# A change to a kernel

A Trainium2 kernel in raw Bass. Each change is traced through the code before it is run; then its result is given, and at the end why.

## The inputs

From the reference program:

~~~python
kernel_name = 'mk_adj_resnorm_d1_adj_r2_4123bd'
_drawn_inputs = setup_inputs
def setup_inputs(seed: int=0):
    np.random.seed(seed)
    _w = jnp.asarray
    def _rec_inputs():
        import jax
        import jax.numpy as jnp
        _gk = jax.random.key(seed)
        x = 7.22e-05 + 1 * jax.random.normal(jax.random.fold_in(_gk, 1), (64, 128, 128), jnp.float32)
        _w = (1.0 + jnp.arange(128, dtype=jnp.float32)) ** (-0.5)
        _w = _w / _w.mean()
        _pij = jnp.clip(0.015625 * _w[:, None] * _w[None, :], 0.0, 1.0)
        _a = jax.random.uniform(jax.random.fold_in(_gk, 2), (64, 128, 128)) < _pij
        _af = _a.astype(jnp.float32)
        adj = _af
        _nm = jnp.ones((64, 128), dtype=bool)
        nodemask = jnp.where(_nm, 1.0, 0.0).astype(jnp.float32)
        return (x, adj, nodemask)
    x, adj, nodemask = _rec_inputs()
    def _L0_gnn_setup():
        import jax, jax.numpy as jnp
        import numpy as np
        B, N, D, C, L = (64, 256, 128, 128, 5)
        EDGE_P = 0.02
        def _gru_cell(m, h, w_ih, w_hh, b_ih, b_hh):
            gi = m @ w_ih.T + b_ih
            gh = h @ w_hh.T + b_hh
            i_r, i_z, i_n = jnp.split(gi, 3, axis=-1)
            h_r, h_z, h_n = jnp.split(gh, 3, axis=-1)
            r = jax.nn.sigmoid(i_r + h_r)
            z = jax.nn.sigmoid(i_z + h_z)
            n = jnp.tanh(i_n + r * h_n)
            return (1.0 - z) * n + z * h
        key = jax.random.key(seed)
        ks = jax.random.split(key, 8)
        x = jax.random.normal(ks[0], (B, N, D), dtype=jnp.float32)
        adj = (jax.random.uniform(ks[1], (B, N, N)) < EDGE_P).astype(jnp.float32)
        mask = jnp.ones((B, N), dtype=jnp.float32)
        s = 1.0 / np.sqrt(C).astype(np.float32)
        weight = jax.random.uniform(ks[2], (L, C, C), minval=-s, maxval=s, dtype=jnp.float32)
        w_ih = jax.random.uniform(ks[3], (3 * C, C), minval=-s, maxval=s, dtype=jnp.float32)
        w_hh = jax.random.uniform(ks[4], (3 * C, C), minval=-s, maxval=s, dtype=jnp.float32)
        b_ih = jax.random.uniform(ks[5], (3 * C,), minval=-s, maxval=s, dtype=jnp.float32)
        b_hh = jax.random.uniform(ks[6], (3 * C,), minval=-s, maxval=s, dtype=jnp.float32)
        return dict(x=x, adj=adj, mask=mask, weight=weight, w_ih=w_ih, w_hh=w_hh, b_ih=b_ih, b_hh=b_hh)
    _L0_gnn_all = _L0_gnn_setup()
    _L0_gnn_in = {k: v for k, v in _L0_gnn_all.items() if k in ('weight', 'w_ih', 'w_hh', 'b_ih', 'b_hh')}
    del _L0_gnn_all
    return {'x': x, 'adj': adj, 'nodemask': nodemask, 'L0_gnn_weight': _L0_gnn_in['weight'], 'L0_gnn_w_ih': _L0_gnn_in['w_ih'], 'L0_gnn_w_hh': _L0_gnn_in['w_hh'], 'L0_gnn_b_ih': _L0_gnn_in['b_ih'], 'L0_gnn_b_hh': _L0_gnn_in['b_hh']}
def setup_inputs(seed=0):
    import zlib
    import numpy as np
    out = dict(_drawn_inputs(seed))
    spreads = {}
    factors = {}
    for name, (base, spread) in spreads.items():
        noise = np.random.default_rng([zlib.crc32(name.encode()), seed]).standard_normal(out[name].shape)
        drawn = base * np.exp(spread * noise) if base else spread * noise
        out[name] = jnp.asarray(drawn.astype(out[name].dtype))
    for name, factor in factors.items():
        out[name] = (out[name] * factor).astype(out[name].dtype)
    return out
~~~

## The kernel

This version passes the check below. Parts that the changes do not touch are left out, as marked.

~~~python
import concourse.bass as bass
from concourse import mybir
from contextlib import ExitStack
def gated_graph_layers(
    nc: bass.Bass,
    x: bass.AP,
    xT: bass.AP,
    adj: bass.AP,
    weightT: bass.AP,
    w_T: bass.AP,
    columns: bass.AP,
    out: bass.AP,
):
    fp32 = mybir.dt.float32
    fp16 = mybir.dt.float16
    i32 = mybir.dt.int32
    ALU = mybir.AluOpType
    ACT = mybir.ActivationFunctionType
    AX = mybir.AxisListType
    RMAX = bass.bass_isa.ReduceOp.max
    ds = bass.ds
    GRAPHS, N, C = x.shape
    LAYERS = weightT.shape[0]
    GATES = 3
    PER_TILE = 4
    W = PER_TILE * N
    TILES = 4
    GROUPS = GRAPHS // (PER_TILE * TILES)
    STEPS = LAYERS * TILES
    LAST = LAYERS - 1
    PAD = TILES
    LN_EPS = 1e-5
    GR, GZ, GN = 0, 1, 2
    EXP_ONE = float(1 << 23)
    TOP = 14
    PEAK = TILES + 5
    PEAK_ALL = PEAK + 1
    SCALES_IN = PEAK + 3
    START = PEAK + 4
    NORM = TILES + 5
    STORE = NORM + 2
    RELOAD = 3
    NORM_DVE, NORM_ACT, NORM_POOL = (0, 1), (2,), (3,)
    LEAD = 2 * TILES
    def after(base, step):
        return base + (step + 1 + LEAD)
    def after_tile(group, t):
        return group * TILES + (t + 1 + LEAD)
    def tile_slots(first):
        return range(first, first + 2 * TILES, 2)
    def layer(step):
        return (step % STEPS) // TILES
    ctx = ExitStack()
    with ctx:
        def sb(name, shape, dt=fp32):
            return ctx.enter_context(nc.sbuf_tensor(name, shape, dt))
        def ps(name):
            return ctx.enter_context(nc.psum_tensor(name, [128, W], fp32))
        def sem(name):
            return ctx.enter_context(nc.semaphore(name))
# ... lines 61 to 63 left out
        BIH, BHH, MASKS = 0, GATES, 2 * GATES
        columns_sb = sb("columns_sb", [128, MASKS + GRAPHS + TILES * PER_TILE])
        bias_rz = sb("bias_rz", [128, 2])
        whh_hi = sb("whh_hi", [128, GATES * C], fp16)
        whh_lo = sb("whh_lo", [128, GATES * C], fp16)
        u_hi = [sb(f"u_hi{l}", [128, GATES * C], fp16) for l in range(LAYERS)]
        u_lo = [sb(f"u_lo{l}", [128, GATES * C], fp16) for l in range(LAYERS)]
        ident = sb("ident", [128, 128])
        w_peak = sb("w_peak", [128, 3])
        w_peaks = sb("w_peaks", [128, 3])
        w_bound = sb("w_bound", [128, 1])
        w_exp = sb("w_exp", [128, 1], i32)
        omega = sb("omega", [128, 1])
        omega_u = sb("omega_u", [128, 1])
        w_cols = sb("w_cols", [128, 2])
        nodes = sb("nodes", [128, (PAD + GROUPS * TILES) * W])
        xT_sb = [sb(f"xT_sb{t}", [128, W + 1]) for t in range(TILES)]
        adj_sb = [sb(f"adj_sb{t}", [128, W]) for t in range(TILES)]
        A = [sb(f"A{t}", [128, W], fp16) for t in range(TILES)]
        NEG, SIG, BHN, INV, OUT, MSK = 0, 1, 2, 3, 4, 5
        next_scale = sb("next_scale", [128, TILES, MSK + PER_TILE])
        scale = [sb(f"scale{t}", [128, MSK + PER_TILE]) for t in range(TILES)]
        peak = sb("peak", [128, TILES])
        peaks = sb("peaks", [128, TILES])
# ... lines 88 to 101 left out
        COLS = TILES * PER_TILE
# ... lines 103 to 112 left out
        P_hn, P_r, P_in, P_z = ps("P_hn"), ps("P_r"), ps("P_in"), ps("P_z")
        P_agg = [ps("P_agg0"), ps("P_agg1")]
        P_T = [ps("P_T0"), ps("P_T1")]
        fold_bank = [P_hn, P_in, P_z, P_T[0], P_T[1]]
        s_w, s_weight, s_columns = sem("s_w"), sem("s_weight"), sem("s_columns")
        s_load = [sem(f"s_load{t}") for t in range(TILES)]
        s_adj = [sem(f"s_adj{t}") for t in range(TILES)]
        s_nodes = [sem(f"s_nodes{t}") for t in range(TILES)]
        s_stored = [sem(f"s_stored{t}") for t in range(TILES)]
        s_node = [sem(f"s_node{t}") for t in range(TILES)]
        s_fill, s_ident, s_zeroed, s_bias = sem("s_fill"), sem("s_ident"), sem("s_zeroed"), sem("s_bias")
        s_fold, s_wpeak, s_wpeaks, s_wchain, s_omega = sem("s_fold"), sem("s_wpeak"), sem("s_wpeaks"), sem("s_wchain"), sem("s_omega")
        s_whi, s_wlo, s_wcols = sem("s_whi"), sem("s_wlo"), sem("s_wcols")
        s_hn, s_r, s_in, s_z, s_agg = sem("s_hn"), sem("s_r"), sem("s_in"), sem("s_z"), sem("s_agg")
        s_rsig, s_zsig, s_ntanh, s_ghi = sem("s_rsig"), sem("s_zsig"), sem("s_ntanh"), sem("s_ghi")
        s_t, s_u, s_v, s_h, s_glo, s_hhi = sem("s_t"), sem("s_u"), sem("s_v"), sem("s_h"), sem("s_glo"), sem("s_hhi")
        s_e, s_hlo = sem("s_e"), sem("s_hlo")
        s_A, s_peak, s_peaks, s_schain, s_scale, s_start, s_live = (
            sem("s_A"), sem("s_peak"), sem("s_peaks"), sem("s_schain"), sem("s_scale"), sem("s_start"), sem("s_live"))
        s_T, s_unscaled, s_total, s_stats, s_norm = sem("s_T"), sem("s_unscaled"), sem("s_total"), sem("s_stats"), sem("s_norm")
        s_finished, s_norm_dve, s_norm_act = sem("s_finished"), sem("s_norm_dve"), sem("s_norm_act")
        s_chain, s_rstd = sem("s_chain"), sem("s_rstd")
        SCALES = 2
        def node_cols(tile):
            return ds((tile + PAD) * W, W)
        def gate(ap, g):
            return ap[:, g * C:(g + 1) * C]
        def graph(ap, b):
            return ap[:, b * N:(b + 1) * N]
        def hi(ap):
            return ap[:, 0:W]
        def lo(ap):
            return ap[:, W:2 * W]
        def column(ap, c):
            return ap[:, c:c + 1]
        def products(engine, group, t):
            tile = group * TILES + t
            engine.tensor_tensor(next_scale[:, t, BHN:OUT + 1:2], next_scale[:, t, SIG:INV + 1:2], w_cols[:, :], ALU.mult)
            engine.tensor_scalar(next_scale[:, t, MSK:MSK + PER_TILE], columns_sb[:, ds(tile * PER_TILE + MASKS, PER_TILE)],
                                 next_scale[:, t, INV:INV + 1], None, ALU.mult).then_inc(s_scale, 1)
        block = ctx.enter_context(nc.Block())
        @block.sync
        def _(sp):
            def load_state(group, t):
                g0 = group * (TILES * PER_TILE) + t * PER_TILE
                sp.dma_start(xT_sb[t][:, 0:W].rearrange("c (b n) -> c b n", b=PER_TILE),
                             xT[ds(g0, PER_TILE), :, :].rearrange("b c n -> c b n")).then_inc(s_load[t], 16)
            def load_adjacency(group, t):
                g0 = group * (TILES * PER_TILE) + t * PER_TILE
                sp.dma_start(adj_sb[t][:, :].rearrange("i (b j) -> i b j", b=PER_TILE),
                             adj[ds(g0, PER_TILE), :, :].rearrange("b i j -> i b j")).then_inc(s_adj[t], 16)
            def load_nodes(group, t):
                g0 = group * (TILES * PER_TILE) + t * PER_TILE
                sp.dma_start(nodes[:, node_cols(group * TILES + t)].rearrange("n (b c) -> n b c", b=PER_TILE),
                             x[ds(g0, PER_TILE), :, :].rearrange("b n c -> n b c")).then_inc(s_nodes[t], 16)
            def reload_tile(group, t):
                sp.wait_ge(s_h, after(group * STEPS, t))
                load_state(group + 1, t)
                load_adjacency(group + 1, t)
                load_nodes(group + 1, t)
            def store_tile(group, t, last=False):
                sp.wait_ge(s_norm, after_tile(group, t))
                if last:
                    sp.wait_ge(s_norm_dve, t + 1)
                    sp.wait_ge(s_norm_act, t + 1)
                g0 = group * (TILES * PER_TILE) + t * PER_TILE
                sp.dma_start(out[ds(g0, PER_TILE), :, :].rearrange("b n c -> n b c"),
                             total[t][:, :].rearrange("n (b c) -> n b c", b=PER_TILE)).then_inc(s_stored[t], 16)
            def to_nodes(base, step):
                t = step % TILES
                sp.wait_ge(s_hlo, after(base, step))
                sp.nop(nofuse=True)
                sp.dma_start_transpose(h_nodes[t][:, :].rearrange("n (b c) -> n b c", b=2 * PER_TILE),
                                       h_parts[t][:, :]).then_inc(s_node[t], 16)
            def group_slots(g, first=False, last=False):
                for k in range(STEPS):
                    to_nodes(g * STEPS, k + TILES - 2)
                    if RELOAD <= k < RELOAD + TILES and not last:
                        reload_tile(g, k - RELOAD)
                    if STORE <= k < STORE + TILES and not first:
                        store_tile(g - 1, k - STORE)
# ... lines 194 to 226 left out
        def _(pe):
            def three_pass(bank, w_hi, w_lo, m_hi, m_lo, first, last):
                nc.tensor.matmul(bank[:, :], w_hi, m_hi, start=first, stop=False)
                nc.tensor.matmul(bank[:, :], w_hi, m_lo, start=False, stop=False)
                return nc.tensor.matmul(bank[:, :], w_lo, m_hi, start=False, stop=last)
            def aggregate(base, group, step):
                t = step % TILES
                pe.wait_ge(s_node[t], (group * LAYERS + (layer(step) + 1)) * 16)
                if layer(step) == 0:
                    pe.wait_ge(s_A, after_tile(group, t))
                pe.wait_ge(s_glo, after(base, step - 2))
                for b in range(PER_TILE):
                    nc.tensor.matmul(graph(P_agg[step % 2], b), graph(hi(h_nodes[t]), b), graph(A[t], b),
                                     start=True, stop=False)
                    mm = nc.tensor.matmul(graph(P_agg[step % 2], b), graph(lo(h_nodes[t]), b), graph(A[t], b),
                                          start=False, stop=True)
                mm.then_inc(s_agg, 1)
            def transpose(base, group, step):
                t = step % TILES
                pe.wait_ge(s_h, after(base, step))
                pe.wait_ge(s_unscaled, after_tile(group, t - 2))
                for b in range(PER_TILE):
                    mm = nc.tensor.transpose(graph(P_T[t % 2], b), graph(hT[t], b), ident[:, :])
                mm.then_inc(s_T, 1)
            def slot(base, group, k):
                t, i, l = k % TILES, k % 2, layer(k)
                h = hi(h_parts[t]), lo(h_parts[t])
                g = g_hi[i][:, :], g_lo[i][:, :]
                pe.wait_ge(s_hlo, after(base, k))
                pe.wait_ge(s_t, after(base, k - 1))
                three_pass(P_hn, gate(whh_hi, GN), gate(whh_lo, GN), *h, True, True).then_inc(s_hn, 1)
                pe.wait_ge(s_rsig, after(base, k - 1))
                three_pass(P_r, gate(whh_hi, GR), gate(whh_lo, GR), *h, True, False)
                pe.wait_ge(s_glo, after(base, k))
                three_pass(P_r, gate(u_hi[l], GR), gate(u_lo[l], GR), *g, False, True).then_inc(s_r, 1)
                pe.wait_ge(s_u, after(base, k - 1))
                three_pass(P_in, gate(u_hi[l], GN), gate(u_lo[l], GN), *g, True, True).then_inc(s_in, 1)
                if layer(k - 2) == LAST:
                    transpose(base, group + (k - 2) // STEPS, k - 2)
                pe.wait_ge(s_zsig, after(base, k - 1))
                three_pass(P_z, gate(whh_hi, GZ), gate(whh_lo, GZ), *h, True, False)
                aggregate(base, group + (k + 1) // STEPS, k + 1)
                three_pass(P_z, gate(u_hi[l], GZ), gate(u_lo[l], GZ), *g, False, True).then_inc(s_z, 1)
            for s in (s_hn, s_r, s_in, s_z, s_agg):
                pe.sem_inc(s, LEAD)
            pe.sem_inc(s_T, LEAD - 2)
            pe.wait_ge(s_w, 16)
            pe.wait_ge(s_weight, 16)
            pe.wait_ge(s_fill, 1)
            for l in range(LAYERS):
                nc.tensor.matmul(fold_bank[l][:, 0:GATES * C], wT_sb[:, l, :], wih_sb,
                                 start=True, stop=True).then_inc(s_fold, 1)
            aggregate(0, 0, 0)
            pe.wait_ge(s_wlo, 2)
            pe.wait_ge(s_ident, 1)
            with pe.Fori(0, GROUPS) as g:
                for k in range(STEPS):
                    slot(g * STEPS, g, k)
            end = GROUPS * STEPS
            transpose(end, GROUPS - 1, -2)
            transpose(end, GROUPS - 1, -1)
        @block.scalar
        def _(act):
            def z_gate(base, step):
                act.wait_ge(s_e, after(base, step - 2))
                act.wait_ge(s_v, after(base, step - 2))
                act.wait_ge(s_z, after(base, step))
                nc.scalar.activation(z_sb[step % 2][:, :], P_z[:, :], ACT.Sigmoid, bias=column(bias_rz, 1),
                                     scale=column(scale[step % TILES], OUT)).then_inc(s_zsig, 1)
            def r_gate(base, group, step):
                if layer(step) == 0:
                    act.wait_ge(s_live, after_tile(group, step % TILES))
                act.wait_ge(s_r, after(base, step))
                act.wait_ge(s_t, after(base, step - 2))
                nc.scalar.activation(r_sb[step % 2][:, :], P_r[:, :], ACT.Sigmoid, bias=column(bias_rz, 0),
                                     scale=column(scale[step % TILES], OUT)).then_inc(s_rsig, 1)
            def n_gate(base, step):
                act.wait_ge(s_u, after(base, step))
                act.wait_ge(s_v, after(base, step - 2))
                nc.scalar.activation(n_sb[step % 2][:, :], u_sb[step % 2][:, :], ACT.Tanh, bias=column(columns_sb, BIH + GN),
                                     scale=column(scale[step % TILES], OUT)).then_inc(s_ntanh, 1)
            def aggregate_high(base, step):
                act.wait_ge(s_agg, after(base, step))
                act.wait_ge(s_z, after(base, step - 2))
                nc.scalar.copy(g_hi[step % 2][:, :], P_agg[step % 2][:, :]).then_inc(s_ghi, 1)
            def scaled_start(group, t):
                act.wait_ge(s_load[t], group * 16 + 16)
                act.wait_ge(s_scale, after_tile(group, t))
                nc.scalar.activation(xT_sb[t][:, 0:W], xT_sb[t][:, 0:W], ACT.Copy,
                                     scale=next_scale[:, t, SIG:SIG + 1]).then_inc(s_start, 1)
            def first_start(t):
                act.wait_ge(s_schain, (t + 1 if t < 2 else TILES) * SCALES)
                nc.scalar.activation(xT_sb[t][:, 0:W], xT_sb[t][:, 0:W], ACT.Copy,
                                     scale=next_scale[:, t, SIG:SIG + 1]).then_inc(s_start, 1)
            def unscale(group, t):
                act.wait_ge(s_stored[t], group * 16 + 32)
                act.wait_ge(s_T, after_tile(group, t))
                for b in range(PER_TILE):
                    ins = nc.scalar.activation(graph(total[t], b), graph(P_T[t % 2], b), ACT.Copy,
                                               scale=column(scale[t], MSK + b))
                ins.then_inc(s_unscaled, 1)
            for s in (s_rsig, s_ntanh, s_ghi, s_start):
                act.sem_inc(s, LEAD)
# ... lines 330 to 368 left out
        def _(dve):
            def minus_change(base, step):
                i = step % 2
                dve.wait_ge(s_ntanh, after(base, step))
                dve.wait_ge(s_zsig, after(base, step))
                nc.vector.scalar_tensor_tensor(out=v_sb[i][:, :], in0=z_sb[i][:, :], scalar=-1.0, in1=n_sb[i][:, :],
                                               op0=ALU.add, op1=ALU.mult).then_inc(s_v, 1)
            def state_high(base, group, step):
                t = step % TILES
                if layer(step) == 0:
                    dve.wait_ge(s_start, after_tile(group, t))
                    src = xT_sb[t]
                else:
                    dve.wait_ge(s_h, after(base, step - TILES))
                    src = hT[t]
                dve.wait_ge(s_z, after(base, step - TILES))
                dve.wait_ge(s_agg, after(base, step - TILES))
                nc.vector.tensor_copy(hi(h_parts[t]), src[:, 0:W]).then_inc(s_hhi, 1)
            def new_state(base, group, step):
                t, i = step % TILES, step % 2
                dve.wait_ge(s_v, after(base, step))
                dve.wait_ge(s_e, after(base, step))
                dve.wait_ge(s_hlo, after(base, step))
                if layer(step) == 0:
                    dve.wait_ge(s_T, after_tile(group + step // STEPS - 1, t))
                nc.vector.scalar_tensor_tensor(out=hT[t][:, :], in0=v_sb[i][:, :], scalar=column(scale[t], NEG),
                                               in1=e_sb[i][:, :], op0=ALU.mult, op1=ALU.add).then_inc(s_h, 1)
            def reset_hidden(base, group, step):
                i = step % 2
                if layer(step) == 0:
                    dve.wait_ge(s_live, after_tile(group, step % TILES))
                dve.wait_ge(s_hn, after(base, step))
                dve.wait_ge(s_rsig, after(base, step))
                nc.vector.scalar_tensor_tensor(out=t_sb[i][:, :], in0=P_hn[:, :], scalar=column(scale[step % TILES], BHN),
                                               in1=r_sb[i][:, :], op0=ALU.add, op1=ALU.mult).then_inc(s_t, 1)
            def candidate(base, step):
                i = step % 2
                dve.wait_ge(s_in, after(base, step))
                dve.wait_ge(s_t, after(base, step))
                dve.wait_ge(s_ntanh, after(base, step - 2))
                nc.vector.tensor_tensor(u_sb[i][:, :], P_in[:, :], t_sb[i][:, :], ALU.add).then_inc(s_u, 1)
            def aggregate_low(base, step):
                i = step % 2
                dve.wait_ge(s_ghi, after(base, step))
                nc.vector.tensor_tensor(g_lo[i][:, :], P_agg[i][:, :], g_hi[i][:, :], ALU.subtract).then_inc(s_glo, 1)
            def adjacency(base, group, t, step):
                dve.wait_ge(s_adj[t], group * 16 + 16)
                dve.wait_ge(s_agg, after(base, step - TILES))
                nc.vector.tensor_scalar(A[t][:, :], adj_sb[t][:, :], 0.0, 1.0 / N, ALU.not_equal, ALU.mult).then_inc(s_A, 1)
            def largest(group, t):
                dve.wait_ge(s_load[t], group * 16 + 16)
                dve.wait_ge(s_peaks, after_tile(group - 1, t))
                nc.vector.tensor_reduce(column(peak, t), xT_sb[t][:, :], AX.X, ALU.max,
                                        apply_absolute_value=True).then_inc(s_peak, 1)
            def sigmas(group, t, count=1):
                tile, cols = group * TILES + t, slice(t, t + count)
                def chained(ins, done):
                    ins.then_inc(s_schain, count)
                    dve.wait_ge(s_schain, tile * SCALES + count * done)
                dve.wait_ge(s_peaks, after_tile(group, t + count - 1))
                dve.wait_ge(s_live, after_tile(group - 1, t + count - 1))
                chained(nc.vector.tensor_scalar(exps[:, cols], peaks[:, cols].bitcast(i32), 1.0 / EXP_ONE, None,
                                                ALU.mult), 1)
                nc.vector.tensor_scalar(next_scale[:, cols, SIG].bitcast(i32), exps[:, cols], -EXP_ONE,
                                        (254 + TOP) * EXP_ONE, ALU.mult, ALU.add)
                nc.vector.tensor_scalar(next_scale[:, cols, NEG].bitcast(i32), exps[:, cols], -EXP_ONE,
                                        (254 + TOP - 256) * EXP_ONE, ALU.mult, ALU.add)
                chained(nc.vector.tensor_scalar(next_scale[:, cols, INV].bitcast(i32), exps[:, cols], EXP_ONE,
                                                -TOP * EXP_ONE, ALU.mult, ALU.add), SCALES)
            def finish(t):
                dve.wait_ge(s_stored[t], 16 * GROUPS + 16)
                dve.wait_ge(s_nodes[t], 16 * GROUPS + 16)
                dve.wait_ge(s_T, after_tile(GROUPS - 1, t))
                x0 = ((GROUPS - 1) * TILES + t + PAD) * W
                for b in range(PER_TILE):
                    ins = nc.vector.scalar_tensor_tensor(out=graph(total[t], b), in0=graph(P_T[t % 2], b),
                                                         scalar=column(scale[t], MSK + b),
                                                         in1=nodes[:, x0 + b * N:x0 + (b + 1) * N],
                                                         op0=ALU.mult, op1=ALU.add)
                ins.then_inc(s_finished, 1)
                dve.wait_ge(s_finished, 1)
            def row_stats(group, t, finished=False):
                if not finished:
                    dve.wait_ge(s_total, after_tile(group, t))
                dve.wait_ge(s_rstd, group + 1)
                for b in range(PER_TILE):
                    ins = nc.vector.bn_stats(stats[:, t * PER_TILE + b, :], graph(total[t], b))
                ins.then_inc(s_stats, 1)
            MOMENTS, GUESS, NEWTON = 3, 1, 3
            CHAIN = MOMENTS + GUESS + 3 * NEWTON
            def chained(ins, count, done):
                ins.then_inc(s_chain, 1)
                dve.wait_ge(s_chain, count * CHAIN + done)
            def moments(count):
                dve.wait_ge(s_stats, after_tile(count, -1))
                even, odd = stats[:, :, 1], stats[:, :, 4]
                nc.vector.tensor_tensor(square_sum[:, :], stats[:, :, 2], stats[:, :, 5], ALU.add)
                nc.vector.tensor_tensor(mean_sum[:, :], even, odd, ALU.add)
                chained(nc.vector.tensor_tensor(mean_gap[:, :], even, odd, ALU.subtract), count, 1)
                nc.vector.tensor_scalar(var_eps[:, :], square_sum[:, :], 1.0 / C, LN_EPS, ALU.mult, ALU.add)
                chained(nc.vector.tensor_tensor(gap_square[:, :], mean_gap[:, :], mean_gap[:, :], ALU.mult), count, 2)
                chained(nc.vector.scalar_tensor_tensor(out=var_eps[:, :], in0=gap_square[:, :], scalar=0.25,
                                                       in1=var_eps[:, :], op0=ALU.mult, op1=ALU.add), count, MOMENTS)
            def first_guess(count):
                dve.wait_ge(s_norm, after_tile(count - 2, TILES - 1))
                nc.vector.tensor_scalar(minus_half[:, :], var_eps[:, :], -0.5, None, ALU.mult)
                chained(nc.vector.tensor_scalar(rstd[:, :].bitcast(i32), var_eps[:, :].bitcast(i32), -0.5,
                                                float(0x5F3759DF), ALU.mult, ALU.add), count, MOMENTS + GUESS)
            def newton_step(count, i):
                done = MOMENTS + GUESS + i * NEWTON
                chained(nc.vector.tensor_tensor(newton[:, :], rstd[:, :], rstd[:, :], ALU.mult), count, done + 1)
                chained(nc.vector.tensor_tensor(newton[:, :], newton[:, :], minus_half[:, :], ALU.mult), count, done + 2)
                chained(nc.vector.scalar_tensor_tensor(out=rstd[:, :], in0=newton[:, :], scalar=1.5, in1=rstd[:, :],
                                                       op0=ALU.add, op1=ALU.mult), count, done + 3)
            def mean_shift(count):
                nc.vector.scalar_tensor_tensor(out=shift[:, :], in0=mean_sum[:, :], scalar=-0.5, in1=rstd[:, :],
                                               op0=ALU.mult, op1=ALU.mult).then_inc(s_rstd, 1)
            for s in (s_t, s_u, s_glo, s_A, s_peak, s_scale):
                dve.sem_inc(s, LEAD)
            dve.sem_inc(s_hhi, LEAD)
            dve.sem_inc(s_v, LEAD - 1)
            dve.sem_inc(s_h, LEAD - 2)
            dve.sem_inc(s_stats, LEAD - 4)
            for t in range(TILES):
                nc.vector.memset(xT_sb[t][:, W:W + 1], 1.0)
            for ap in (P_T[1][:, GATES * C:W], P_z[:, GATES * C:W], total[0][:, :], v_sb[0][:, :],
                       *[scale[t][:, :] for t in range(TILES)]):
                ins = nc.vector.memset(ap, 0.0)
            ins.then_inc(s_fill, 1)
            dve.wait_ge(s_fill, 1)
            largest(0, 0)
            dve.wait_ge(s_w, 16)
            nc.vector.tensor_reduce(w_peak[:, 0:2], w_sb[:, :, :], AX.X, ALU.max, apply_absolute_value=True)
            sigmas(0, 0)
            largest(0, 1)
            dve.wait_ge(s_weight, 16)
            nc.vector.tensor_reduce(w_peak[:, 2:3], wT_sb[:, :, :], AX.XY, ALU.max,
                                    apply_absolute_value=True).then_inc(s_wpeak, 1)
            state_high(0, 0, 0)
            def w_chained(ins, done):
                ins.then_inc(s_wchain, 1)
                dve.wait_ge(s_wchain, done)
            def u_low(l):
                dve.wait_ge(s_whi, l + 2)
                nc.vector.scalar_tensor_tensor(out=u_lo[l][:, :], in0=fold_bank[l][:, 0:GATES * C], scalar=omega_u[:, :],
                                               in1=u_hi[l][:, :], op0=ALU.mult, op1=ALU.subtract).then_inc(s_wlo, 1)
            dve.wait_ge(s_wpeaks, 1)
            w_chained(nc.vector.scalar_tensor_tensor(out=w_bound[:, :], in0=w_peaks[:, 2:3], scalar=float(N * C),
                                                     in1=w_peaks[:, 0:1], op0=ALU.mult, op1=ALU.mult), 1)
            w_chained(nc.vector.tensor_tensor(w_bound[:, :], w_bound[:, :], w_peaks[:, 1:2], ALU.max), 2)
            w_chained(nc.vector.tensor_scalar(w_bound[:, :], w_bound[:, :], 2.0 ** -60, None, ALU.max), 3)
            w_chained(nc.vector.tensor_scalar(w_exp[:, :], w_bound[:, :].bitcast(i32), 1.0 / EXP_ONE, None, ALU.mult), 4)
            nc.vector.tensor_scalar(omega[:, :].bitcast(i32), w_exp[:, :], -EXP_ONE, (254 + TOP) * EXP_ONE, ALU.mult, ALU.add)
            w_chained(nc.vector.tensor_scalar(w_cols[:, 1:2].bitcast(i32), w_exp[:, :], EXP_ONE, -TOP * EXP_ONE,
                                              ALU.mult, ALU.add), 5)
            nc.vector.tensor_scalar(omega_u[:, :], omega[:, :], float(N), None, ALU.mult).then_inc(s_omega, 1)
            dve.wait_ge(s_columns, 16)
            nc.vector.tensor_tensor(w_cols[:, 0:1], column(columns_sb, BHH + GN), omega[:, :], ALU.mult).then_inc(s_wcols, 1)
            sigmas(0, 1)
            adjacency(0, 0, 0, 0)
            dve.wait_ge(s_whi, 1)
            nc.vector.scalar_tensor_tensor(out=whh_lo[:, :], in0=whh_sb, scalar=omega[:, :], in1=whh_hi[:, :],
                                           op0=ALU.mult, op1=ALU.subtract).then_inc(s_wlo, 1)
            state_high(0, 0, 1)
            for l in range(2):
                u_low(l)
            for t in range(2, TILES):
                largest(0, t)
            for l in range(2, LAYERS - 1):
                u_low(l)
            aggregate_low(0, 0)
            sigmas(0, 2, TILES - 2)
            u_low(LAYERS - 1)
            adjacency(0, 0, 1, 1)
            with dve.Fori(0, GROUPS) as g:
                base = g * STEPS
                for k in range(STEPS):
                    new_state(base, g, k - 2)
                    state_high(base, g + (k + TILES - 2) // STEPS, k + TILES - 2)
                    if k in tile_slots(PEAK):
                        largest(g + 1, (k - PEAK) // 2)
                    if k in tile_slots(SCALES_IN):
                        sigmas(g + 1, (k - SCALES_IN) // 2)
                        products(nc.vector, g + 1, (k - SCALES_IN) // 2)
                    if k == NORM - 5:
                        moments(g)
                    if k == NORM - 4:
                        first_guess(g)
# ... lines 557 to 583 left out
            for t in range(TILES):
                for b in NORM_DVE:
                    col = t * PER_TILE + b
                    ins = nc.vector.tensor_scalar(graph(total[t], b), graph(total[t], b), column(rstd, col),
                                                  column(shift, col), ALU.mult, ALU.add)
                ins.then_inc(s_norm_dve, 1)
        @block.gpsimd
        def _(pool):
            def keep_part(base, step):
                t, i = step % TILES, step % 2
                src = xT_sb[t] if layer(step) == 0 else hT[t]
                pool.wait_ge(s_h, after(base, step - 2))
                pool.wait_ge(s_zsig, after(base, step))
                nc.gpsimd.tensor_tensor(e_sb[i][:, :], z_sb[i][:, :], src[:, 0:W], ALU.mult).then_inc(s_e, 1)
            def state_low(base, step):
                t = step % TILES
                src = xT_sb[t] if layer(step) == 0 else hT[t]
                pool.wait_ge(s_hhi, after(base, step))
                nc.gpsimd.tensor_tensor(lo(h_parts[t]), src[:, 0:W], hi(h_parts[t]), ALU.subtract).then_inc(s_hlo, 1)
            def peak_of_all(t, count=1):
                nc.gpsimd.partition_all_reduce(peaks[:, t:t + count], peak[:, t:t + count], 128,
                                               RMAX).then_inc(s_peaks, count)
            def wait_for_live(base, group, t, step):
                pool.wait_ge(s_scale, after_tile(group, t))
                pool.wait_ge(s_start, after_tile(group, t))
                pool.wait_ge(s_h, after(base, step - TILES))
                pool.wait_ge(s_unscaled, after_tile(group - 1, t))
            def make_live(t):
                nc.gpsimd.tensor_copy(scale[t][:, :], next_scale[:, t, :]).then_inc(s_live, 1)
            def residual(group, t):
                pool.wait_ge(s_nodes[t], group * 16 + 32)
                pool.wait_ge(s_unscaled, after_tile(group, t))
                nc.gpsimd.tensor_tensor(total[t][:, :], total[t][:, :], nodes[:, node_cols(group * TILES + t)],
                                        ALU.add).then_inc(s_total, 1)
            def normalize(t, graphs=range(PER_TILE)):
                for b in graphs:
                    col = t * PER_TILE + b
                    ins = nc.gpsimd.tensor_scalar(graph(total[t], b), graph(total[t], b), column(rstd, col),
                                                  column(shift, col), ALU.mult, ALU.add)
                ins.then_inc(s_norm, 1)
            pool.sem_inc(s_e, LEAD - 1)
            pool.sem_inc(s_total, LEAD - 3)
            pool.sem_inc(s_norm, LEAD - TILES)
            for s in (s_hlo, s_peaks, s_live):
                pool.sem_inc(s, LEAD)
            for ap in (hT[TILES - 1][:, :], n_sb[1][:, :], e_sb[0][:, :], stats[:, :, :], columns_sb[:, MASKS + GRAPHS:]):
                nc.gpsimd.memset(ap, 0.0)
            nc.gpsimd.memset(ident[:, :], 0.0).then_inc(s_zeroed, 1)
            pool.wait_ge(s_zeroed, 1)
            for t in range(2):
                pool.wait_ge(s_peak, after_tile(0, t))
                peak_of_all(t)
            pool.wait_ge(s_wpeak, 1)
            nc.gpsimd.partition_all_reduce(w_peaks[:, :], w_peak[:, :], 128, RMAX).then_inc(s_wpeaks, 1)
            nc.gpsimd.affine_select(out=ident[:, :], in_=ident[:, :], compare_op=ALU.not_equal, fill=1.0,
                                    base=0, pattern=[[-1, 128]], channel_multiplier=1).then_inc(s_ident, 1)
            for t in range(2):
                state_low(0, t)
            pool.wait_ge(s_peak, after_tile(0, TILES - 1))
            peak_of_all(2, TILES - 2)
            pool.wait_ge(s_columns, 16)
            nc.gpsimd.tensor_tensor(bias_rz[:, :], columns_sb[:, BIH:BIH + 2], columns_sb[:, BHH:BHH + 2],
                                    ALU.add).then_inc(s_bias, 1)
            pool.wait_ge(s_wcols, 1)
            for t in range(2):
                products(nc.gpsimd, 0, t)
            pool.wait_ge(s_fill, 1)
            pool.wait_ge(s_scale, after_tile(0, 0))
            make_live(0)
            pool.wait_ge(s_schain, TILES * SCALES)
            for t in range(2, TILES):
                products(nc.gpsimd, 0, t)
            nc.gpsimd.memset(nodes[:, 0:PAD * W], 0.0).then_inc(s_zeroed, 1)
            pool.wait_ge(s_zeroed, 2)
            with pool.Fori(0, GROUPS) as g:
                base = g * STEPS
                for k in range(STEPS):
                    state_low(base, k + TILES - 2)
                    if k in tile_slots(PEAK_ALL):
                        pool.wait_ge(s_peak, after_tile(g + 1, (k - PEAK_ALL) // 2))
                    if k == NORM:
                        pool.wait_ge(s_rstd, g + 1)
                    keep_part(base, k - 1)
                    if layer(k + 1) == 0:
                        wait_for_live(base, g + (k + 1) // STEPS, (k + 1) % TILES, k + 1)
                        pool.nop(nofuse=True)
                        make_live((k + 1) % TILES)
                    if layer(k - 3) == LAST:
                        residual(g + (k - 3) // STEPS, (k - 3) % TILES)
                    if k in tile_slots(PEAK_ALL):
                        peak_of_all((k - PEAK_ALL) // 2)
                    if NORM <= k < NORM + TILES:
                        normalize(k - NORM)
            end = GROUPS * STEPS
            keep_part(end, -1)
            for t in range(1, TILES - 1):
                residual(GROUPS - 1, t)
            pool.wait_ge(s_rstd, GROUPS + 1)
            for t in range(TILES):
                normalize(t, NORM_POOL)
def kernel(x, adj, nodemask, L0_gnn_weight, L0_gnn_w_ih, L0_gnn_w_hh, L0_gnn_b_ih, L0_gnn_b_hh):
# ... lines 685 to 701 left out
    for name, a in laid_out.items():
        a = np.ascontiguousarray(a)
        arrays[f"in_{name}"] = a
        args.append(nc.dram_tensor(f"in_{name}", a.shape, mb.dt.from_np(a.dtype), kind="ExternalInput").ap())
    args.append(nc.dram_tensor("out_h", x.shape, mb.dt.from_np(x.dtype), kind="ExternalOutput").ap())
# ... lines 707 to 710 left out
~~~

## The check

Each version is built for the chip and then run in the instruction-level simulator with its race detector on. The run must end, and the outputs must be finite and agree with the reference within bounds. A version can fail by a data race, a semaphore race, a deadlock, NaN or inf, wrong values, a read of memory that it has not written, or a refusal by the build. The simulator fills memory that was never written with NaN and refuses most reads of bytes that still belong to an earlier tile.

## Change 1, to the kernel above

~~~diff
--- before.py
+++ after.py
@@ -17,7 +17,6 @@
     ALU = mybir.AluOpType
     ACT = mybir.ActivationFunctionType
     AX = mybir.AxisListType
-    RMAX = bass.bass_isa.ReduceOp.max
     ds = bass.ds
     GRAPHS, N, C = x.shape
     LAYERS = weightT.shape[0]
@@ -69,6 +68,8 @@
         u_hi = [sb(f"u_hi{l}", [128, GATES * C], fp16) for l in range(LAYERS)]
         u_lo = [sb(f"u_lo{l}", [128, GATES * C], fp16) for l in range(LAYERS)]
         ident = sb("ident", [128, 128])
+        col_no = sb("col_no", [128, 32])
+        row_no = sb("row_no", [128, 32])
         w_peak = sb("w_peak", [128, 3])
         w_peaks = sb("w_peaks", [128, 3])
         w_bound = sb("w_bound", [128, 1])
@@ -120,6 +121,7 @@
         s_nodes = [sem(f"s_nodes{t}") for t in range(TILES)]
         s_stored = [sem(f"s_stored{t}") for t in range(TILES)]
         s_node = [sem(f"s_node{t}") for t in range(TILES)]
+        s_spread, s_wspread, s_eye = sem("s_spread"), sem("s_wspread"), sem("s_eye")
         s_fill, s_ident, s_zeroed, s_bias = sem("s_fill"), sem("s_ident"), sem("s_zeroed"), sem("s_bias")
         s_fold, s_wpeak, s_wpeaks, s_wchain, s_omega = sem("s_fold"), sem("s_wpeak"), sem("s_wpeaks"), sem("s_wchain"), sem("s_omega")
         s_whi, s_wlo, s_wcols = sem("s_whi"), sem("s_wlo"), sem("s_wcols")
@@ -248,6 +250,13 @@
                 for b in range(PER_TILE):
                     mm = nc.tensor.transpose(graph(P_T[t % 2], b), graph(hT[t], b), ident[:, :])
                 mm.then_inc(s_T, 1)
+            def spread_peak(bank, cols, t):
+                return nc.tensor.transpose(bank[:, cols * 128:(cols + 1) * 128],
+                                           column(peak, t).to_broadcast([128, 128]), ident[:, :])
+            def spread_peaks(group, t):
+                pe.wait_ge(s_peak, after_tile(group, t))
+                pe.wait_ge(s_unscaled, after_tile(group - 2, TILES - 1))
+                spread_peak(P_T[t % 2], t // 2, t).then_inc(s_spread, 1)
             def slot(base, group, k):
                 t, i, l = k % TILES, k % 2, layer(k)
                 h = hi(h_parts[t]), lo(h_parts[t])
@@ -261,6 +270,10 @@
                 three_pass(P_r, gate(u_hi[l], GR), gate(u_lo[l], GR), *g, False, True).then_inc(s_r, 1)
                 pe.wait_ge(s_u, after(base, k - 1))
                 three_pass(P_in, gate(u_hi[l], GN), gate(u_lo[l], GN), *g, True, True).then_inc(s_in, 1)
+                if k in tile_slots(PEAK_ALL):
+                    spread_peaks(group + 1, (k - PEAK_ALL) // 2)
+                if k == STEPS - 2:
+                    pe.wait_ge(s_peaks, after_tile(group + 1, TILES - 1))
                 if layer(k - 2) == LAST:
                     transpose(base, group + (k - 2) // STEPS, k - 2)
                 pe.wait_ge(s_zsig, after(base, k - 1))
@@ -270,15 +283,27 @@
             for s in (s_hn, s_r, s_in, s_z, s_agg):
                 pe.sem_inc(s, LEAD)
             pe.sem_inc(s_T, LEAD - 2)
+            pe.sem_inc(s_spread, LEAD)
+            pe.wait_ge(s_ident, 1)
+            pe.wait_ge(s_peak, after_tile(0, 0))
+            spread_peak(P_agg[1], 0, 0).then_inc(s_spread, 1)
+            pe.wait_ge(s_wpeak, 1)
+            for c in range(3):
+                mm = nc.tensor.transpose(graph(P_r, c), column(w_peak, c).to_broadcast([128, 128]), ident[:, :])
+            mm.then_inc(s_wspread, 1)
             pe.wait_ge(s_w, 16)
             pe.wait_ge(s_weight, 16)
             pe.wait_ge(s_fill, 1)
             for l in range(LAYERS):
                 nc.tensor.matmul(fold_bank[l][:, 0:GATES * C], wT_sb[:, l, :], wih_sb,
                                  start=True, stop=True).then_inc(s_fold, 1)
+                if 1 <= l < TILES:
+                    pe.wait_ge(s_peak, after_tile(0, l))
+                    spread_peak(P_agg[1], l, l).then_inc(s_spread, 1)
             aggregate(0, 0, 0)
             pe.wait_ge(s_wlo, 2)
-            pe.wait_ge(s_ident, 1)
+            pe.wait_ge(s_wpeaks, 1)
+            pe.wait_ge(s_peaks, after_tile(0, TILES - 1))
             with pe.Fori(0, GROUPS) as g:
                 for k in range(STEPS):
                     slot(g * STEPS, g, k)
@@ -420,6 +445,12 @@
                 dve.wait_ge(s_peaks, after_tile(group - 1, t))
                 nc.vector.tensor_reduce(column(peak, t), xT_sb[t][:, :], AX.X, ALU.max,
                                         apply_absolute_value=True).then_inc(s_peak, 1)
+            def peak_of_all(group, t):
+                dve.wait_ge(s_spread, after_tile(group, t))
+                nc.vector.tensor_reduce(column(peaks, t), graph(P_T[t % 2], t // 2), AX.X, ALU.max).then_inc(s_peaks, 1)
+            def first_peak(t):
+                dve.wait_ge(s_spread, after_tile(0, t))
+                nc.vector.tensor_reduce(column(peaks, t), graph(P_agg[1], t), AX.X, ALU.max).then_inc(s_peaks, 1)
             def sigmas(group, t, count=1):
                 tile, cols = group * TILES + t, slice(t, t + count)
                 def chained(ins, done):
@@ -489,22 +520,37 @@
             dve.sem_inc(s_v, LEAD - 1)
             dve.sem_inc(s_h, LEAD - 2)
             dve.sem_inc(s_stats, LEAD - 4)
-            for t in range(TILES):
+            dve.sem_inc(s_peaks, LEAD)
+            def eyed(ins, done):
+                ins.then_inc(s_eye, 1)
+                dve.wait_ge(s_eye, done)
+            nc.vector.memset(xT_sb[0][:, W:W + 1], 1.0)
+            eyed(nc.vector.memset(col_no[:, 0:1], 0.0), 1)
+            for i in range(5):
+                eyed(nc.vector.tensor_scalar(col_no[:, 1 << i:2 << i], col_no[:, 0:1 << i], float(1 << i), None, ALU.add), i + 2)
+            eyed(nc.vector.transpose(row_no[:, :], col_no[:, :]), 7)
+            dve.wait_ge(s_zeroed, 1)
+            for q in range(0, 128, 32):
+                ins = nc.vector.tensor_scalar(ident[q:q + 32, q:q + 32], col_no[q:q + 32, :], row_no[q:q + 32, 0:1],
+                                              None, ALU.is_equal)
+            ins.then_inc(s_ident, 1)
+            largest(0, 0)
+            for t in range(1, TILES):
                 nc.vector.memset(xT_sb[t][:, W:W + 1], 1.0)
             for ap in (P_T[1][:, GATES * C:W], P_z[:, GATES * C:W], total[0][:, :], v_sb[0][:, :],
                        *[scale[t][:, :] for t in range(TILES)]):
                 ins = nc.vector.memset(ap, 0.0)
             ins.then_inc(s_fill, 1)
             dve.wait_ge(s_fill, 1)
-            largest(0, 0)
+            first_peak(0)
+            sigmas(0, 0)
             dve.wait_ge(s_w, 16)
             nc.vector.tensor_reduce(w_peak[:, 0:2], w_sb[:, :, :], AX.X, ALU.max, apply_absolute_value=True)
-            sigmas(0, 0)
-            largest(0, 1)
+            state_high(0, 0, 0)
             dve.wait_ge(s_weight, 16)
             nc.vector.tensor_reduce(w_peak[:, 2:3], wT_sb[:, :, :], AX.XY, ALU.max,
                                     apply_absolute_value=True).then_inc(s_wpeak, 1)
-            state_high(0, 0, 0)
+            largest(0, 1)
             def w_chained(ins, done):
                 ins.then_inc(s_wchain, 1)
                 dve.wait_ge(s_wchain, done)
@@ -512,6 +558,9 @@
                 dve.wait_ge(s_whi, l + 2)
                 nc.vector.scalar_tensor_tensor(out=u_lo[l][:, :], in0=fold_bank[l][:, 0:GATES * C], scalar=omega_u[:, :],
                                                in1=u_hi[l][:, :], op0=ALU.mult, op1=ALU.subtract).then_inc(s_wlo, 1)
+            dve.wait_ge(s_wspread, 1)
+            nc.vector.tensor_reduce(w_peaks[:, :], P_r[:, 0:3 * 128].rearrange("p (c k) -> p c k", c=3), AX.X,
+                                    ALU.max).then_inc(s_wpeaks, 1)
             dve.wait_ge(s_wpeaks, 1)
             w_chained(nc.vector.scalar_tensor_tensor(out=w_bound[:, :], in0=w_peaks[:, 2:3], scalar=float(N * C),
                                                      in1=w_peaks[:, 0:1], op0=ALU.mult, op1=ALU.mult), 1)
@@ -524,6 +573,7 @@
             nc.vector.tensor_scalar(omega_u[:, :], omega[:, :], float(N), None, ALU.mult).then_inc(s_omega, 1)
             dve.wait_ge(s_columns, 16)
             nc.vector.tensor_tensor(w_cols[:, 0:1], column(columns_sb, BHH + GN), omega[:, :], ALU.mult).then_inc(s_wcols, 1)
+            first_peak(1)
             sigmas(0, 1)
             adjacency(0, 0, 0, 0)
             dve.wait_ge(s_whi, 1)
@@ -536,8 +586,10 @@
                 largest(0, t)
             for l in range(2, LAYERS - 1):
                 u_low(l)
+            for t in range(2, TILES):
+                first_peak(t)
+            sigmas(0, 2, TILES - 2)
             aggregate_low(0, 0)
-            sigmas(0, 2, TILES - 2)
             u_low(LAYERS - 1)
             adjacency(0, 0, 1, 1)
             with dve.Fori(0, GROUPS) as g:
@@ -547,6 +599,8 @@
                     state_high(base, g + (k + TILES - 2) // STEPS, k + TILES - 2)
                     if k in tile_slots(PEAK):
                         largest(g + 1, (k - PEAK) // 2)
+                    if k in tile_slots(PEAK_ALL + 1):
+                        peak_of_all(g + 1, (k - PEAK_ALL - 1) // 2)
                     if k in tile_slots(SCALES_IN):
                         sigmas(g + 1, (k - SCALES_IN) // 2)
                         products(nc.vector, g + 1, (k - SCALES_IN) // 2)
@@ -600,9 +654,6 @@
                 src = xT_sb[t] if layer(step) == 0 else hT[t]
                 pool.wait_ge(s_hhi, after(base, step))
                 nc.gpsimd.tensor_tensor(lo(h_parts[t]), src[:, 0:W], hi(h_parts[t]), ALU.subtract).then_inc(s_hlo, 1)
-            def peak_of_all(t, count=1):
-                nc.gpsimd.partition_all_reduce(peaks[:, t:t + count], peak[:, t:t + count], 128,
-                                               RMAX).then_inc(s_peaks, count)
             def wait_for_live(base, group, t, step):
                 pool.wait_ge(s_scale, after_tile(group, t))
                 pool.wait_ge(s_start, after_tile(group, t))
@@ -624,23 +675,13 @@
             pool.sem_inc(s_e, LEAD - 1)
             pool.sem_inc(s_total, LEAD - 3)
             pool.sem_inc(s_norm, LEAD - TILES)
-            for s in (s_hlo, s_peaks, s_live):
+            for s in (s_hlo, s_live):
                 pool.sem_inc(s, LEAD)
+            nc.gpsimd.memset(ident[:, :], 0.0).then_inc(s_zeroed, 1)
             for ap in (hT[TILES - 1][:, :], n_sb[1][:, :], e_sb[0][:, :], stats[:, :, :], columns_sb[:, MASKS + GRAPHS:]):
                 nc.gpsimd.memset(ap, 0.0)
-            nc.gpsimd.memset(ident[:, :], 0.0).then_inc(s_zeroed, 1)
-            pool.wait_ge(s_zeroed, 1)
-            for t in range(2):
-                pool.wait_ge(s_peak, after_tile(0, t))
-                peak_of_all(t)
-            pool.wait_ge(s_wpeak, 1)
-            nc.gpsimd.partition_all_reduce(w_peaks[:, :], w_peak[:, :], 128, RMAX).then_inc(s_wpeaks, 1)
-            nc.gpsimd.affine_select(out=ident[:, :], in_=ident[:, :], compare_op=ALU.not_equal, fill=1.0,
-                                    base=0, pattern=[[-1, 128]], channel_multiplier=1).then_inc(s_ident, 1)
             for t in range(2):
                 state_low(0, t)
-            pool.wait_ge(s_peak, after_tile(0, TILES - 1))
-            peak_of_all(2, TILES - 2)
             pool.wait_ge(s_columns, 16)
             nc.gpsimd.tensor_tensor(bias_rz[:, :], columns_sb[:, BIH:BIH + 2], columns_sb[:, BHH:BHH + 2],
                                     ALU.add).then_inc(s_bias, 1)
@@ -659,8 +700,6 @@
                 base = g * STEPS
                 for k in range(STEPS):
                     state_low(base, k + TILES - 2)
-                    if k in tile_slots(PEAK_ALL):
-                        pool.wait_ge(s_peak, after_tile(g + 1, (k - PEAK_ALL) // 2))
                     if k == NORM:
                         pool.wait_ge(s_rstd, g + 1)
                     keep_part(base, k - 1)
@@ -670,8 +709,6 @@
                         make_live((k + 1) % TILES)
                     if layer(k - 3) == LAST:
                         residual(g + (k - 3) // STEPS, (k - 3) % TILES)
-                    if k in tile_slots(PEAK_ALL):
-                        peak_of_all((k - PEAK_ALL) // 2)
                     if NORM <= k < NORM + TILES:
                         normalize(k - NORM)
             end = GROUPS * STEPS
~~~

### Trace

1. Diff in order, with constants GROUPS=4, STEPS=20, LEAD=8, PEAK=9, PEAK_ALL=10, SCALES_IN=12, `after_tile(g,t)`=4g+t+9.
 - `RMAX` goes; `col_no`, `row_no` [128,32] fp32 arrive (256 B per partition).
 - Three new semaphores: `s_spread`, `s_wspread`, `s_eye`.
 - PE: `spread_peak`/`spread_peaks` write 128 columns of `P_T[t % 2]`. Slots 10, 12, 14, 16 call them; slot 18 waits on `s_peaks`.
 - PE prologue: spreads into `P_agg[1]`, three `w_peak` spreads into `P_r`, waits on `s_wpeaks` and `s_peaks`.
 - DVE: `peak_of_all`, `first_peak`, identity built on DVE, prologue reordered, `w_peaks` reduced from `P_r`, `peak_of_all` at k=11, 13, 15, 17.
 - Pool: both reduces, `affine_select`, the `s_zeroed` 1 wait and the `s_peak`/`s_wpeak` waits go; the `ident` memset moves first; the `s_peaks` lead moves to DVE.

2. Identity. `col_no[:,0:1]`=0, then i=0..4 fills columns 1, 2:4, 4:8, 8:16, 16:32 by adding 1<<i, giving column j = j. The `s_eye` waits run 1, then 2 to 6, then 7 after the transpose. The DVE transpose works on 32×32 blocks (the Trainium skill, VectorE page), so `row_no[p,0]` = p mod 32. Four `is_equal` blocks at partitions 0, 32, 64, 96 write the diagonal; the rest is zero from Pool's memset, ordered by `dve.wait_ge(s_zeroed, 1)`. All SBUF operands start in the same quadrant. Pool no longer writes `ident` afterwards. Correct.

3. The spread value. The transpose computes in.T @ identity; with `peak` broadcast across 128 columns, out[i,j] = peak[j] on every partition. The max along the free axis is the all-partition max, and the inputs are already absolute. Output, input and identity are fp32, and PSUM is written by TensorE and read by DVE, which the memory page permits. Each later transpose clears bits over the bank but not data, so earlier columns stay readable.

4. Start of the prologue. PE raises `s_spread` to 8, waits `s_ident` 1 and `s_peak` 9. DVE sets `xT_sb[0][:, W:W + 1]` before the waited `s_eye` chain, then `largest(0, 0)`, whose `s_peaks` wait is 5 ≤ 8, gives `s_peak` 9. The spread gives `s_spread` 9; `first_peak(0)` gives `s_peaks` 9; `sigmas(0, 0)` passes and `s_schain` reaches 2. `state_high(0, 0, 0)` needs `first_start(0)`, which waits for just that 2. ACT's exact prologue order is left out, but the former DVE code also needed this start before `s_omega`.

5. Weights. DVE raises `s_wpeak` after both reductions; PE waits and writes `P_r` columns 0:384, raising `s_wspread`. DVE reads [128,3,128] into [128,3] and waits on `s_wpeaks`. Slot 0 writes `P_r` only after `pe.wait_ge(s_wpeaks, 1)`. No cycle.

6. Folding interleaved with spreads. Could PE block on `s_peak` 11 while DVE needs a fold? DVE reaches `largest(0, 2)` after `u_low(1)`, needing fold 2; PE has issued folds l=0, 1, 2 by then. `s_peak` 12 follows from `largest(0, 3)` directly. `u_low(3)` needs fold l=3, which PE issues after the spread of t=2. `first_peak(3)` needs `s_spread` 12, after fold l=3. `aggregate` follows, and `s_A` 9 comes from the earlier `adjacency(0, 0, 0, 0)`. `sigmas(0, 2, 2)` now sits before `aggregate_low(0, 0)`, needing only `s_peaks` 12 and the preset `s_live` 8. No cycle.

7. Bank `P_agg[1]` in the prologue. Spread 1 waits for `largest(0, 1)`, queued behind `first_peak(0)`; spread 2 waits for `largest(0, 2)`, behind `first_peak(1)`. Spread 3 is different: it waits `s_peak` 12, while `first_peak(2)` waits only `s_spread` 11. Columns 384:512 are written and 256:384 read in one bank, with no direct semaphore between them. In between DVE runs `u_low(2)` and `u_low(3)`. The latter waits `s_whi` 5, which follows fold l=3 through ACT, and spread 3 is the next PE instruction after that fold. The short write should therefore end before ACT's and DVE's passes do, and `largest(0, 3)` is already done before `u_low(2)`. The bytes are disjoint, so no wrong data follows; ACT's fold waits are left out. A strict bank-level ordering check could still object: this remains open as a risk.

8. First loop writes. `aggregate` for step 1 into `P_agg[1]` comes after the wait for `s_peaks` 12. This covers all `first_peak` reads.

9. Loop, g=0. DVE k=9 `largest(1, 0)` gives `s_peak` 13; PE slot 10 spreads into `P_T[0]`; DVE k=11 reduces; k=12 `sigmas(1, 0)` waits `s_peaks` 13. For t=2, slot 14 reuses `P_T[0]`, columns 128:256. Its wait on `largest` at DVE k=13 puts it behind the k=11 read. For t=3, slot 16 waits on k=15, behind the k=13 read of `P_T[1]`. Slot 18 waits `s_peaks` 16 = 8+4+4 before the state transposes. Earlier users of these banks are covered by `s_unscaled` ≥ `after_tile(g-1, 3)`, 8 at g=0; that semaphore's preset is left out.

10. A middle and last trip. At g=2 slot 18 wants 24 = 8+4·4; at g=3 it wants 28 = 8+4·5. Both counts match four per group. `largest(4, t)` existed before, so its loads are unchanged. Reuse of `peak` waits `s_peaks` of the preceding group, itself behind the spread's read. PE slot 16 needs only earlier DVE work, so DVE k=17 does not close a cycle with slot 18.

11. Pool's removed waits. Could DVE read `e_sb[0]` before Pool's memset, now without the former `s_peaks` order? `new_state` for step -2 sees `s_e` already 7. However, DVE first passes `aggregate_low(0, 0)`: `s_ghi` ← `s_agg` ← `s_node[0]` ← `s_hlo` 9 ← `state_low(0, 0)`, queued behind the memsets on every Pool core. This orders `n_sb`, `stats` and the padded columns as well. Pool's own `hT[3]` read in `keep_part` is behind `pool.wait_ge(s_zeroed, 2)`. `products` for t=0, 1 is behind `state_low(0, 1)`, whose `s_hhi` 10 follows `sigmas(0, 1)`. Closed.

12. Semaphores: `s_spread` is raised by PE alone, `s_peaks` by DVE alone, `s_zeroed` by Pool alone; no wait has rival increments.

13. Weighing: every byte has a writer and an order, counts balance, and no cycle appears. The riskiest access is `first_peak(2)` against spread 3 in one bank, kept apart by disjoint columns and the `u_low(3)` chain rather than by a semaphore. The forecast is a pass, with a bank conflict as the main alternative.

Verdict before the run: it passes the check (chance of passing: 69 in 100).

### Result

The version failed with a data race.

~~~text
PsumBankConflict: PSUM bank conflict (core 0): DVE READ(P_agg1) and the earlier PE WRITE(P_agg1) both use PSUM bank 5, partitions 0-31, and nothing orders them: the earlier instruction is PE instruction #11 and engine DVE is only synchronized with PE instructions through #10.
Prior Instruction I-522 :  PE Matmult wait:S[s_peak]>=12 out=[dt.float32@P_agg1_set+384:[[512, 128], [1, 128]]] in=[dt.float32@ident_set:[[128, 128], [1, 128]], dt.float32@peak_set+3:[[4, 128], [0, 128]]] start_tensor_calc=True stop_tensor_calc=True is_transpose=True tile_size=(128, 128) tile_position=(0, 0)  update:S[s_spread]++1
Current Instruction I-1963 : DVE TensorReduce wait:S[s_spread]>=11 out=[dt.float32@peaks_set+2:[[4, 128], [1, 1]]] in=[dt.float32@P_agg1_set+256:[[512, 128], [1, 128]]] op=AluOpType.max axis=AxisListType.X  update:S[s_peaks]++1
~~~

## Trying a fix

Step 7 found this and left it open. PE #11, the transpose waiting `s_peak` 12, writes `P_agg1` columns 384:512. `first_peak(2)` reads 256:384 after only `s_spread` 11, which covers PE #10. Disjoint bytes do not separate bank 5. The reader must wait for `s_spread` 12, since holding back PE would need a new order.

~~~diff
--- before.py
+++ after.py
@@ -587,4 +587,5 @@
             for l in range(2, LAYERS - 1):
                 u_low(l)
+            dve.wait_ge(s_spread, after_tile(0, TILES - 1))
             for t in range(2, TILES):
                 first_peak(t)
~~~

The new wait is for 12 = 8 + 4, so both late reads follow the last prologue spread. That spread needs only `largest(0, 3)`, queued earlier on DVE, and folds that wait for nothing later, so no cycle arises. Spreads 1 and 2 and the loop's spreads already follow the previous read of their bank through `s_peak`. The remaining risk is a second fault in left-out lines or in the DVE-built identity. Chance of passing: 82 in 100.

The patched version passed the check.

The run confirms the cure in the simulator; nothing was run on a chip. It gives up only the overlap of spread 3 with `first_peak(2)`. One claim of the try is false, and one is unsupported. "which covers PE #10": in PE's printed order, counted from the first spread as #1, `s_spread` 11 comes from #9, and #10 is fold `l=3`, which DVE follows through `s_whi` 5 in `u_low(3)`. Unsupported is "would need a new order": PE could likely wait for `s_peaks` 11 before spread 3, as folds 2 and 3 are already issued, though this rests on ACT's left-out fold waits. Besides `s_peak`, the spreads of slots 10 and 12 follow ACT's reads through `s_unscaled` too.

## Why change 1 failed

The rule that decides the case is the message's and the Trainium skill's PSUM page: guard by bank × quadrant, not by address. Before the change these maxima were taken by Pool's `partition_all_reduce` from `peak` to `peaks`, both in SBUF, so no bank was shared.

On a chip an overlap raises `PSUM_COLLISION` and spoils the read, by that page. The fold chain makes an overlap improbable in time without excluding it; not run.

The trace in hindsight. Step 7 found the exact pair and the exact gap: "with no direct semaphore between them". It then assumed that timing could stand in for order ("The short write should therefore end before ACT's and DVE's passes do") and that "The bytes are disjoint, so no wrong data follows". The second claim is false by the PSUM page: disjoint columns of one bank × quadrant still collide, and colliding reads mostly return wrong data.

Its own fact decided the case: spread 3 comes after fold `l=3`, so a wait met by that fold says nothing about the spread. Step 13 repeated the error and ranked the conflict below a pass. The patched version replaces the timing argument with a wait.

To carry over. When several TensorE writes and VectorE reads share a PSUM bank in the same quadrant in pieces, check that each read's wait covers every write to that bank × quadrant that can already be issued, not only the write of its own columns. A semaphore met by an earlier PE instruction does not cover the next one, however short.
